# A change to a kernel

A Trainium2 kernel in Tile for eight cores. Each change is traced through the code before it is run; then its result is given, and at the end why.

## The inputs

From the reference program:

~~~python
kernel_name = 'mk_flamingo_gated_d1_seqx_r8_82ab09'
~~~

The reference program's inputs, by name, type and shape, before any split over the cores:

~~~text
x: bfloat16 [8, 128, 256]
ctx_2048: bfloat16 [8, 128, 256]
g_xattn: bfloat16 [1]
g_ffn: bfloat16 [1]
L0_xattn_Wq: bfloat16 [128, 128]
L0_xattn_bq: bfloat16 [128]
L0_xattn_Wk: bfloat16 [128, 128]
L0_xattn_bk: bfloat16 [128]
L0_xattn_Wv: bfloat16 [128, 128]
L0_xattn_bv: bfloat16 [128]
L0_xattn_Wo: bfloat16 [128, 128]
L0_xattn_bo: bfloat16 [128]
L0_ffn_w_router: bfloat16 [256, 32]
L0_ffn_corr_bias: bfloat16 [32]
L0_ffn_gate_w: bfloat16 [32, 256, 176]
L0_ffn_up_w: bfloat16 [32, 256, 176]
L0_ffn_down_w: bfloat16 [32, 176, 256]
L0_ffn_sh_gate_w: bfloat16 [256, 352]
L0_ffn_sh_up_w: bfloat16 [256, 352]
L0_ffn_sh_down_w: bfloat16 [352, 256]
~~~

## The kernel

This version passes the check below.

~~~python
import numpy as np
from concourse import bass, mybir
from concourse.libnrt import (
    PhysicalAddress,
    get_dma_mask_from_physical,
    logical_to_physical_core_id,
)
from concourse.masks import make_identity
BF = mybir.dt.bfloat16
F32 = mybir.dt.float32
ACT = mybir.ActivationFunctionType
ALU = mybir.AluOpType
AX = mybir.AxisListType
PE, POOL = mybir.EngineType.PE, mybir.EngineType.Pool
B, C, T = 8, 128, 256
NH, KC = 16, 8
SCALE = 1.0 / np.sqrt(KC)
E, M = 32, 176
NG, EG = 4, 8
NJ = EG * M // 128
EPS = 1e-5
def input_shard_spec():
    core = ("core_a", "core_b", "hbm")
    return {"x": (core, None, None), "ctx_2048": (core, None, None)}
def kernel(tc, ins, outs):
    nc = tc.nc
    out = outs[0]
    with (
        nc.allow_non_contiguous_dma("bias columns"),
        tc.sbuf_pool(name="const", bufs=1) as const,
        tc.sbuf_pool(name="wts", bufs=1) as wts,
        tc.sbuf_pool(name="work", bufs=1) as work,
        tc.sbuf_pool(name="rot", bufs=3) as rot,
        tc.psum_pool(name="psb", bufs=5) as psb,
        tc.psum_pool(name="psm", bufs=2) as psm,
        tc.psum_pool(name="psa", bufs=1) as psa,
    ):
        nc.scalar.preload_act_table_set("natural_log_exp_and_others")
        eps_c = const.tile([128, 1], F32, name="eps_c")
        nc.gpsimd.memset(eps_c[:], EPS)
        x_sb = work.tile([128, T], BF, name="x_sb")
        c_sb = work.tile([128, T], BF, name="c_sb")
        w4 = work.tile([128, 4, 128], BF, name="w4")
        nc.sync.dma_start(out=x_sb[:], in_=ins["x"][0])
        nc.scalar.dma_start(out=c_sb[:], in_=ins["ctx_2048"][0])
        nc.sync.dma_start(out=w4[:, 0, :], in_=ins["L0_xattn_Wk"][:, :])
        nc.scalar.dma_start(out=w4[:, 1, :], in_=ins["L0_xattn_Wq"][:, :])
        nc.gpsimd.dma_start(out=w4[:, 2, :], in_=ins["L0_xattn_Wv"][:, :])
        nc.gpsimd.dma_start(out=w4[:, 3, :], in_=ins["L0_xattn_Wo"][:, :])
        bcol = work.tile([128, 4], BF, name="bcol")
        for i, nm in enumerate(("bk", "bq", "bv", "bo")):
            eng = (nc.sync, nc.scalar)[i % 2]
            eng.dma_start(out=bcol[:, i : i + 1], in_=ins["L0_xattn_" + nm][:, None])
        gts = work.tile([128, 2], BF, name="gts")
        nc.gpsimd.dma_start(out=gts[:, 0:1], in_=ins["g_xattn"][None, :].to_broadcast((128, 1)))
        nc.gpsimd.dma_start(out=gts[:, 1:2], in_=ins["g_ffn"][None, :].to_broadcast((128, 1)))
        cb_b = work.tile([128, E], BF, name="cb_b")
        nc.gpsimd.dma_start(out=cb_b[:], in_=ins["L0_ffn_corr_bias"][None, :].to_broadcast((128, E)))
        wr_b = work.tile([128, 2, E], BF, name="wr_b")
        nc.gpsimd.dma_start(out=wr_b[:], in_=ins["L0_ffn_w_router"].rearrange("(p k) e -> p k e", k=2))
        shg = wts.tile([128, 2, 352], BF, name="shg")
        shu = wts.tile([128, 2, 352], BF, name="shu")
        shd = wts.tile([88, 4, 256], BF, name="shd")
        nc.sync.dma_start(out=shg[:], in_=ins["L0_ffn_sh_gate_w"].rearrange("(p k) m -> p k m", k=2))
        nc.sync.dma_start(out=shu[:], in_=ins["L0_ffn_sh_up_w"].rearrange("(p k) m -> p k m", k=2))
        gw, uw, dw = [], [], []
        for g in range(NG):
            gw.append(wts.tile([128, 2, EG, M], BF, name=f"gw{g}"))
            uw.append(wts.tile([128, 2, EG, M], BF, name=f"uw{g}"))
            dw.append(wts.tile([128, NJ, 256], BF, name=f"dw{g}"))
        for g in range(NG):
            es = slice(g * EG, (g + 1) * EG)
            nc.sync.dma_start(out=gw[g][:], in_=ins["L0_ffn_gate_w"][es].rearrange("e (p k) m -> p k e m", k=2))
            nc.sync.dma_start(out=uw[g][:], in_=ins["L0_ffn_up_w"][es].rearrange("e (p k) m -> p k e m", k=2))
            if g == 0:
                nc.sync.dma_start(out=shd[:], in_=ins["L0_ffn_sh_down_w"].rearrange("(p j) h -> p j h", j=4))
            nc.sync.dma_start(
                out=dw[g][:],
                in_=ins["L0_ffn_down_w"][es].rearrange("e m h -> (e m) h").rearrange("(p j) h -> p j h", j=NJ),
            )
        ident = const.tile([128, 128], BF, name="ident")
        identf = const.tile([128, 128], F32, name="identf")
        make_identity(nc, ident[:])
        make_identity(nc, identf[:])
        mask = const.tile([128, 4], F32, name="mask")
        nc.vector.reduce_sum(
            out=mask[:], in_=ident[:].rearrange("p (i j r) -> p j i r", i=4, j=4, r=8), axis=AX.XY
        )
        bkm = const.tile([128, 4], F32, name="bkm")
        nc.vector.tensor_scalar(out=bkm[:], in0=mask[:], scalar1=bcol[:, 0:1], scalar2=None, op0=ALU.mult)
        tg = const.tile([128, 2], F32, name="tg")
        nc.scalar.activation(tg[:], gts[:], ACT.Exp, scale=2.0)
        nc.vector.tensor_scalar(out=tg[:], in0=tg[:], scalar1=1.0, scalar2=None, op0=ALU.add)
        nc.vector.reciprocal(out=tg[:], in_=tg[:])
        nc.vector.tensor_scalar(out=tg[:], in0=tg[:], scalar1=-2.0, scalar2=1.0, op0=ALU.mult, op1=ALU.add)
        def layernorm_stats(src, nm):
            st = work.tile([128, 6], F32, name=nm + "st")
            mv = work.tile([128, 2], F32, name=nm + "mv")
            rs = work.tile([128, 1], F32, name=nm + "rs")
            nc.vector.bn_stats(out=st[:], in_=src)
            nc.vector.bn_aggr(out=mv[:], in_=st[:])
            nc.scalar.activation(rs[:], mv[:, 1:2], ACT.Ln, bias=eps_c[:])
            nc.scalar.activation(rs[:], rs[:], ACT.Exp, scale=-0.5)
            return mv, rs
        mv1, rs1 = layernorm_stats(x_sb[:], "l1")
        xn = work.tile([128, T], BF, name="xn")
        nc.vector.tensor_scalar(
            out=xn[:], in0=x_sb[:], scalar1=mv1[:, 0:1], scalar2=rs1[:], op0=ALU.subtract, op1=ALU.mult
        )
        wT_ps = psm.tile([128, 4, 128], BF, name="wT_ps", tag="m")
        wT = work.tile([128, 4, 128], BF, name="wT")
        for i in range(4):
            nc.tensor.transpose(wT_ps[:, i, :], w4[:, i, :], ident[:])
        nc.vector.tensor_copy(out=wT[:, 0:2, :], in_=wT_ps[:, 0:2, :])
        nc.scalar.copy(out=wT[:, 2:4, :], in_=wT_ps[:, 2:4, :])
        k_ps = psm.tile([128, T], F32, name="k_ps", tag="m")
        nc.tensor.matmul(k_ps[:], wT[:, 0, :], c_sb[:], start=True, stop=True)
        km = work.tile([128, 4, T], BF, name="km")
        for j in range(4):
            nc.scalar.activation(
                km[:, j, :], k_ps[:], ACT.Identity, scale=mask[:, j : j + 1], bias=bkm[:, j : j + 1]
            )
        q_ps = psm.tile([128, T], F32, name="q_ps", tag="m")
        nc.tensor.matmul(q_ps[:], wT[:, 1, :], xn[:], start=True, stop=True)
        q = work.tile([128, T], BF, name="q")
        nc.vector.tensor_scalar(out=q[:], in0=q_ps[:], scalar1=bcol[:, 1:2], scalar2=None, op0=ALU.add)
        va = work.tile([128, 2, NH, KC + 1], BF, name="va")
        nc.gpsimd.memset(va[:], 1.0)
        v_ps = psm.tile([128, 2, 128], F32, name="v_ps", tag="m")
        for s in range(2):
            nc.tensor.matmul(v_ps[:, s, :], c_sb[:, s * 128 : (s + 1) * 128], wT[:, 2, :], start=True, stop=True)
        for s in range(2):
            nc.vector.tensor_copy(
                out=va[:, s, :, 0:KC], in_=v_ps[:, s, :].rearrange("p (h k) -> p h k", h=NH)
            )
        bo_ps = psm.tile([128, 1], F32, name="bo_ps", tag="m")
        nc.tensor.matmul(bo_ps[:], wT[:, 3, :], bcol[:, 2:3], start=True, stop=True)
        boe = work.tile([128, 1], F32, name="boe")
        nc.vector.tensor_scalar(
            out=boe[:], in0=bo_ps[:], scalar1=bcol[:, 3:4], scalar2=None, op0=ALU.add
        )
        boe2 = work.tile([128, 1], F32, name="boe2")
        nc.vector.tensor_tensor(out=boe2[:], in0=boe[:], in1=tg[:, 0:1], op=ALU.mult)
        xb = work.tile([128, T], F32, name="xb")
        nc.vector.tensor_scalar(out=xb[:], in0=x_sb[:], scalar1=boe2[:], scalar2=None, op0=ALU.add)
        pT = work.tile([128, 2, NH, T], BF, name="pT")
        o_ps = psa.tile([128, 2, NH, KC + 1], F32, name="o_ps", tag="acc")
        for jp in range(2):
            for s in range(2):
                for i in range(4):
                    sc = psb.tile([128, 2, T], F32, name="sc", tag="b")
                    for jj in range(2):
                        j = jp * 2 + jj
                        nc.tensor.matmul(
                            sc[:, jj, :],
                            km[32 * i : 32 * i + 32, j, s * 128 : (s + 1) * 128],
                            q[32 * i : 32 * i + 32, :],
                            start=True,
                            stop=True,
                        )
                    h0 = 4 * i + 2 * jp
                    nc.scalar.activation(pT[:, s, h0 : h0 + 2, :], sc[:], ACT.Exp, scale=float(SCALE))
            for i in range(4):
                for h in range(4 * i + 2 * jp, 4 * i + 2 * jp + 2):
                    for tt in range(2):
                        for s in range(2):
                            nc.tensor.matmul(
                                o_ps[:, tt, h, :],
                                pT[:, s, h, tt * 128 : (tt + 1) * 128],
                                va[:, s, h, :],
                                start=(s == 0),
                                stop=(s == 1),
                            )
        rec = work.tile([128, 2, NH], F32, name="rec")
        nc.vector.reciprocal(out=rec[:], in_=o_ps[:, :, :, KC])
        o_sb = work.tile([128, 2, NH, KC], BF, name="o_sb")
        for tt in range(2):
            nc.vector.tensor_tensor(
                out=o_sb[:, tt], in0=o_ps[:, tt, :, 0:KC],
                in1=rec[:, tt, :, None].to_broadcast((128, NH, KC)), op=ALU.mult,
            )
        oT_ps = psm.tile([128, 2, 128], BF, name="oT_ps", tag="m")
        for tt in range(2):
            nc.tensor.transpose(oT_ps[:, tt, :], o_sb[:, tt].rearrange("p h k -> p (h k)"), ident[:])
        oT = work.tile([128, T], BF, name="oT")
        nc.vector.tensor_copy(out=oT[:], in_=oT_ps[:].rearrange("p a b -> p (a b)"))
        wo_ps = psm.tile([128, T], F32, name="wo_ps", tag="m")
        nc.tensor.matmul(wo_ps[:], wT[:, 3, :], oT[:], start=True, stop=True)
        x2 = work.tile([128, T], F32, name="x2")
        nc.vector.scalar_tensor_tensor(
            out=x2[:], in0=wo_ps[:], scalar=tg[:, 0:1], in1=xb[:], op0=ALU.mult, op1=ALU.add
        )
        mv2, rs2 = layernorm_stats(x2[:], "l2")
        xf = work.tile([128, T], F32, name="xf")
        nc.vector.tensor_scalar(
            out=xf[:], in0=x2[:], scalar1=mv2[:, 0:1], scalar2=rs2[:], op0=ALU.subtract, op1=ALU.mult
        )
        xT_ps = psm.tile([128, 2, 128], F32, name="xT_ps", tag="m")
        for k in range(2):
            nc.tensor.transpose(xT_ps[:, k, :], xf[:].rearrange("p (h k) -> p k h", k=2)[:, k, :], identf[:])
        xT = work.tile([128, 2, 128], BF, name="xT")
        xTf = work.tile([128, 2, 128], F32, name="xTf")
        nc.scalar.copy(out=xT[:], in_=xT_ps[:])
        nc.vector.tensor_copy(out=xTf[:], in_=xT_ps[:])
        wr = work.tile([128, 2, E], F32, name="wr")
        nc.gpsimd.tensor_copy(out=wr[:], in_=wr_b[:])
        cbp = work.tile([128, E], F32, name="cbp")
        nc.gpsimd.tensor_scalar(out=cbp[:], in0=cb_b[:], scalar1=0.5, scalar2=None, op0=ALU.add)
        lg_ps = psm.tile([128, E], F32, name="lg_ps", tag="m")
        for k in range(2):
            nc.tensor.matmul(lg_ps[:], xTf[:, k, :], wr[:, k, :], start=(k == 0), stop=(k == 1))
        th = work.tile([128, E], F32, name="th")
        nc.scalar.activation(th[:], lg_ps[:], ACT.Tanh, scale=0.5)
        sfc = work.tile([128, E], F32, name="sfc")
        nc.vector.scalar_tensor_tensor(
            out=sfc[:], in0=th[:], scalar=0.5, in1=cbp[:], op0=ALU.mult, op1=ALU.add
        )
        sig = work.tile([128, E], F32, name="sig")
        nc.gpsimd.tensor_scalar(out=sig[:], in0=th[:], scalar1=0.5, scalar2=0.5, op0=ALU.mult, op1=ALU.add)
        f = sfc[:].rearrange("p (g e) -> p g e", e=4)
        ps = work.tile([128, 8, 6], F32, name="ps")
        nc.vector.tensor_tensor(out=ps[:, :, 0:3], in0=f[:, :, 0:3], in1=f[:, :, 1:4], op=ALU.add)
        nc.vector.tensor_tensor(out=ps[:, :, 3:5], in0=f[:, :, 0:2], in1=f[:, :, 2:4], op=ALU.add)
        nc.vector.tensor_tensor(out=ps[:, :, 5:6], in0=f[:, :, 0:1], in1=f[:, :, 3:4], op=ALU.add)
        gs = work.tile([128, 8], F32, name="gs")
        nc.vector.reduce_max(out=gs[:], in_=ps[:], axis=AX.X)
        g8 = work.tile([128, 8], F32, name="g8")
        nc.vector.max(out=g8[:], in_=gs[:])
        pen = work.tile([128, 8], F32, name="pen")
        nc.vector.tensor_scalar(
            out=pen[:], in0=gs[:], scalar1=g8[:, 3:4], scalar2=-1e30, op0=ALU.is_lt, op1=ALU.mult
        )
        mk = work.tile([128, E], F32, name="mk")
        nc.vector.tensor_tensor(
            out=mk[:].rearrange("p (g e) -> p g e", e=4), in0=f, in1=pen[:, :, None].to_broadcast((128, 8, 4)), op=ALU.add
        )
        m8 = work.tile([128, 8], F32, name="m8")
        nc.vector.max(out=m8[:], in_=mk[:])
        comb = work.tile([128, E, 16], BF, name="comb")
        nc.vector.scalar_tensor_tensor(
            out=comb[:],
            in0=mk[:, :, None].to_broadcast((128, E, 16)),
            scalar=m8[:, 5:6],
            in1=sig[:, :, None].to_broadcast((128, E, 16)),
            op0=ALU.is_ge,
            op1=ALU.mult,
        )
        cb_ps = psm.tile([128, NG, 128], BF, name="cb_ps", tag="m")
        for g in range(NG):
            nc.tensor.transpose(
                cb_ps[:, g, :], comb[:].rearrange("p e r -> p (e r)")[:, g * 128 : (g + 1) * 128], ident[:]
            )
        cb = work.tile([128, NG, 128], BF, name="cb")
        nc.vector.tensor_copy(out=cb[:], in_=cb_ps[:])
        y_ps = psa.tile([128, T], F32, name="y_ps", tag="acc")
        n_down = [0]
        total = 4 + NG * NJ
        def batch(js, np_, lhs_g, lhs_u, rhs_d, cbg):
            n = len(js)
            g_ps = psb.tile([128, 4, 128], F32, name="g_ps", tag="b")
            u_ps = psb.tile([128, 4, 128], F32, name="u_ps", tag="b")
            for ps_, lhs in ((g_ps, lhs_g), (u_ps, lhs_u)):
                for a, j in enumerate(js):
                    for k in range(2):
                        nc.tensor.matmul(ps_[:np_, a, :], lhs(k, j), xT[:, k, :], start=(k == 0), stop=(k == 1))
            sg = rot.tile([128, 4, 128], BF, name="sg")
            nc.scalar.activation(sg[:np_, :n], g_ps[:np_, :n], ACT.Silu)
            hh = rot.tile([128, 4, 128], BF, name="hh")
            nc.vector.tensor_tensor(out=hh[:np_, :n], in0=u_ps[:np_, :n], in1=sg[:np_, :n], op=ALU.mult)
            if cbg is not None:
                h2 = rot.tile([128, 4, 128], BF, name="h2")
                nc.vector.tensor_tensor(
                    out=h2[:, :n], in0=hh[:, :n], in1=cbg[:, None, :].to_broadcast((128, n, 128)), op=ALU.mult
                )
                hh = h2
            def down():
                for a, j in enumerate(js):
                    nc.tensor.matmul(
                        y_ps[:], hh[:np_, a, :], rhs_d(j), start=(n_down[0] == 0), stop=(n_down[0] == total - 1)
                    )
                    n_down[0] += 1
            return down
        pend = []
        pend.append(
            batch(
                range(4), 88,
                lambda k, j: shg[:, k, :].rearrange("p (q j) -> p j q", j=4)[:, j, :],
                lambda k, j: shu[:, k, :].rearrange("p (q j) -> p j q", j=4)[:, j, :],
                lambda j: shd[:, j, :], None,
            )
        )
        for g in range(NG):
            for js in (range(0, 4), range(4, 8), range(8, 11)):
                pend.append(
                    batch(
                        js, 128,
                        lambda k, j, g=g: gw[g][:, k].rearrange("p e (q j) -> p j (e q)", j=NJ)[:, j],
                        lambda k, j, g=g: uw[g][:, k].rearrange("p e (q j) -> p j (e q)", j=NJ)[:, j],
                        lambda j, g=g: dw[g][:, j, :], cb[:, g, :],
                    )
                )
                if len(pend) > 2:
                    pend.pop(0)()
        for d in pend:
            d()
        y = work.tile([128, T], BF, name="y")
        nc.vector.scalar_tensor_tensor(
            out=y[:], in0=y_ps[:], scalar=tg[:, 1:2], in1=x2[:], op0=ALU.mult, op1=ALU.add
        )
        every = work.tile([128, B, T], BF, name="every")
        nc.gpsimd.memset(every[:], 0.0)
        with tc.collective(replica_groups=[list(range(8))], shared_outs=[every[:]], sems=1) as cc:
            (recv,) = cc.sems
            for arm in tc.SwitchCoreId([POOL], n=256):
                rank = arm.logical % 8
                lg0 = arm.logical - rank
                par = arm.node_id_4 & 1
                src = arm.pa.phys
                dst = logical_to_physical_core_id(lg0, par, trn_type="TRN2")
                pa = PhysicalAddress.from_phys(dst, node_id=arm.node_id_4)
                if rank:
                    cc.remote_dma(
                        every[:, rank, :], y[:], remote_sem=recv, pid=pa.pnc, routing_id=pa.rid,
                        dma_engine_mask=get_dma_mask_from_physical(src, dst),
                    )
                else:
                    inc = sum(
                        bin(
                            get_dma_mask_from_physical(
                                logical_to_physical_core_id(lg0 + r, par, trn_type="TRN2"), dst
                            )
                        ).count("1")
                        for r in range(1, 8)
                    )
                    cc.wait_entry_barrier(synchronizes=[every[:]])
                    cc.wait_inc(recv, inc, acquire=[every[:]])
        nc.scalar.dma_start(out=out[0], in_=y[:])
        nc.sync.dma_start(out=out[1:8].rearrange("b c t -> c b t"), in_=every[:, 1:8, :])
~~~

## The check

Each version is built for the chip and then run in the instruction-level simulator with its race detector on. The run must end, and the outputs must be finite and agree with the reference within bounds. A version can fail by a data race, a semaphore race, a deadlock, NaN or inf, wrong values, a read of memory that it has not written, or a refusal by the build. The simulator fills memory that was never written with NaN and refuses most reads of bytes that still belong to an earlier tile. Tile gives a tile its slot at its first write; tiles of one tag take their slots in the order in which the code first writes them, while other ready work may be reordered; a deadlock over slots is found when the kernel is built. The race detector takes semaphore waits and drains, with what follows from them, as order. Queue order serves between TensorE's matmuls and transposes, except in the row-tile case below; on another engine it does not order a compute instruction's write after an earlier compute instruction's read, whatever the distance. It also counts as data races, when nothing orders them, two engines on one PSUM bank and 32-partition quadrant, reads included; two matmuls from different row tiles of one tiling mode into one bank and quadrant; and two Pool instructions in which different Q7 cores both read or both write the same 16 partitions, the cores being counted from each operand's start partition. A wait on an engine's compute instruction covers its earlier compute instructions. Most reads of SBUF or PSUM bytes last written under another tensor's name are refused, padding included.

## Change 1, to the kernel above

~~~diff
--- before.py
+++ after.py
@@ -8,10 +8,13 @@
 from concourse.masks import make_identity
 BF = mybir.dt.bfloat16
 F32 = mybir.dt.float32
+F16 = mybir.dt.float16
+I32 = mybir.dt.int32
 ACT = mybir.ActivationFunctionType
 ALU = mybir.AluOpType
 AX = mybir.AxisListType
-PE, POOL = mybir.EngineType.PE, mybir.EngineType.Pool
+ET = mybir.EngineType
+PE, POOL = ET.PE, ET.Pool
 B, C, T = 8, 128, 256
 NH, KC = 16, 8
 SCALE = 1.0 / np.sqrt(KC)
@@ -22,78 +25,114 @@
 def input_shard_spec():
     core = ("core_a", "core_b", "hbm")
     return {"x": (core, None, None), "ctx_2048": (core, None, None)}
+def softmax_true_max(nc, work, rot, psb, psm, ident, q, km, va, o_ps):
+    for tt in range(2):
+        ts = slice(tt * 128, (tt + 1) * 128)
+        for h in range(NH):
+            i, j = h // 4, h % 4
+            rows = slice(32 * i, 32 * i + 32)
+            f_ps = psb.tile([128, T], F32, name="f_ps", tag="b")
+            nc.tensor.matmul(f_ps[:], q[rows, ts], km[rows, j, :], start=True, stop=True)
+            nm = rot.tile([128, 1], F32, name="nm")
+            nc.vector.reduce_max(out=nm[:], in_=f_ps[:], axis=AX.X)
+            nc.vector.tensor_scalar(out=nm[:], in0=nm[:], scalar1=-float(SCALE), scalar2=None, op0=ALU.mult)
+            fp = rot.tile([128, T], BF, name="fp")
+            nc.scalar.activation(fp[:], f_ps[:], ACT.Exp, scale=float(SCALE), bias=nm[:])
+            ft_ps = psm.tile([128, 2, 128], BF, name="ft_ps", tag="m")
+            ft = rot.tile([128, 2, 128], BF, name="ft")
+            for s in range(2):
+                nc.tensor.transpose(ft_ps[:, s, :], fp[:, s * 128 : (s + 1) * 128], ident[:])
+            nc.vector.tensor_copy(out=ft[:], in_=ft_ps[:])
+            for s in range(2):
+                nc.tensor.matmul(o_ps[:, tt, h, :], ft[:, s, :], va[:, s, h, :], start=(s == 0), stop=(s == 1))
 def kernel(tc, ins, outs):
     nc = tc.nc
     out = outs[0]
+    A = "L0_xattn_"
+    F = "L0_ffn_"
     with (
         nc.allow_non_contiguous_dma("bias columns"),
         tc.sbuf_pool(name="const", bufs=1) as const,
         tc.sbuf_pool(name="wts", bufs=1) as wts,
         tc.sbuf_pool(name="work", bufs=1) as work,
-        tc.sbuf_pool(name="rot", bufs=3) as rot,
+        tc.sbuf_pool(name="rot", bufs=6) as rot,
         tc.psum_pool(name="psb", bufs=5) as psb,
         tc.psum_pool(name="psm", bufs=2) as psm,
         tc.psum_pool(name="psa", bufs=1) as psa,
+        tc.manual_schedule(engines={ET.PE, ET.Activation, ET.DVE, ET.Pool, ET.SP}),
     ):
         nc.scalar.preload_act_table_set("natural_log_exp_and_others")
-        eps_c = const.tile([128, 1], F32, name="eps_c")
-        nc.gpsimd.memset(eps_c[:], EPS)
         x_sb = work.tile([128, T], BF, name="x_sb")
         c_sb = work.tile([128, T], BF, name="c_sb")
         w4 = work.tile([128, 4, 128], BF, name="w4")
-        nc.sync.dma_start(out=x_sb[:], in_=ins["x"][0])
-        nc.scalar.dma_start(out=c_sb[:], in_=ins["ctx_2048"][0])
-        nc.sync.dma_start(out=w4[:, 0, :], in_=ins["L0_xattn_Wk"][:, :])
-        nc.scalar.dma_start(out=w4[:, 1, :], in_=ins["L0_xattn_Wq"][:, :])
-        nc.gpsimd.dma_start(out=w4[:, 2, :], in_=ins["L0_xattn_Wv"][:, :])
-        nc.gpsimd.dma_start(out=w4[:, 3, :], in_=ins["L0_xattn_Wo"][:, :])
         bcol = work.tile([128, 4], BF, name="bcol")
-        for i, nm in enumerate(("bk", "bq", "bv", "bo")):
-            eng = (nc.sync, nc.scalar)[i % 2]
-            eng.dma_start(out=bcol[:, i : i + 1], in_=ins["L0_xattn_" + nm][:, None])
         gts = work.tile([128, 2], BF, name="gts")
-        nc.gpsimd.dma_start(out=gts[:, 0:1], in_=ins["g_xattn"][None, :].to_broadcast((128, 1)))
-        nc.gpsimd.dma_start(out=gts[:, 1:2], in_=ins["g_ffn"][None, :].to_broadcast((128, 1)))
         cb_b = work.tile([128, E], BF, name="cb_b")
-        nc.gpsimd.dma_start(out=cb_b[:], in_=ins["L0_ffn_corr_bias"][None, :].to_broadcast((128, E)))
         wr_b = work.tile([128, 2, E], BF, name="wr_b")
-        nc.gpsimd.dma_start(out=wr_b[:], in_=ins["L0_ffn_w_router"].rearrange("(p k) e -> p k e", k=2))
         shg = wts.tile([128, 2, 352], BF, name="shg")
         shu = wts.tile([128, 2, 352], BF, name="shu")
-        shd = wts.tile([88, 4, 256], BF, name="shd")
-        nc.sync.dma_start(out=shg[:], in_=ins["L0_ffn_sh_gate_w"].rearrange("(p k) m -> p k m", k=2))
-        nc.sync.dma_start(out=shu[:], in_=ins["L0_ffn_sh_up_w"].rearrange("(p k) m -> p k m", k=2))
-        gw, uw, dw = [], [], []
+        shd = wts.tile([128, 3, 256], BF, name="shd")
+        gs_, us_, gw, uw, dw = [], [], [], [], []
         for g in range(NG):
+            gs_.append(wts.tile([128, EG, 2, M], BF, name=f"gs{g}"))
+            us_.append(wts.tile([128, EG, 2, M], BF, name=f"us{g}"))
             gw.append(wts.tile([128, 2, EG, M], BF, name=f"gw{g}"))
             uw.append(wts.tile([128, 2, EG, M], BF, name=f"uw{g}"))
             dw.append(wts.tile([128, NJ, 256], BF, name=f"dw{g}"))
-        for g in range(NG):
+        def load_gu(stage, g, nm):
             es = slice(g * EG, (g + 1) * EG)
-            nc.sync.dma_start(out=gw[g][:], in_=ins["L0_ffn_gate_w"][es].rearrange("e (p k) m -> p k e m", k=2))
-            nc.sync.dma_start(out=uw[g][:], in_=ins["L0_ffn_up_w"][es].rearrange("e (p k) m -> p k e m", k=2))
-            if g == 0:
-                nc.sync.dma_start(out=shd[:], in_=ins["L0_ffn_sh_down_w"].rearrange("(p j) h -> p j h", j=4))
+            nc.sync.dma_start(out=stage[g][:], in_=ins[F + nm][es].rearrange("e (p k) m -> p e k m", k=2))
+        def load_d(g):
+            es = slice(g * EG, (g + 1) * EG)
             nc.sync.dma_start(
                 out=dw[g][:],
-                in_=ins["L0_ffn_down_w"][es].rearrange("e m h -> (e m) h").rearrange("(p j) h -> p j h", j=NJ),
-            )
+                in_=ins[F + "down_w"][es].rearrange("e m h -> (e m) h").rearrange("(p j) h -> p j h", j=NJ),
+            )
+        nc.sync.dma_start(out=x_sb[:], in_=ins["x"][0])
+        nc.sync.dma_start(out=w4[:, 0, :], in_=ins[A + "Wk"][:, :])
+        nc.sync.dma_start(out=w4[:, 1, :], in_=ins[A + "Wq"][:, :])
+        nc.sync.dma_start(out=c_sb[:], in_=ins["ctx_2048"][0])
+        nc.sync.dma_start(out=w4[:, 2, :], in_=ins[A + "Wv"][:, :])
+        load_gu(gs_, 0, "gate_w")
+        nc.sync.dma_start(out=w4[:, 3, :], in_=ins[A + "Wo"][:, :])
+        nc.sync.dma_start(out=wr_b[:], in_=ins[F + "w_router"].rearrange("(p k) e -> p k e", k=2))
+        nc.sync.dma_start(out=cb_b[:], in_=ins[F + "corr_bias"][None, :].to_broadcast((128, E)))
+        nc.sync.dma_start(out=bcol[:, 2:3], in_=ins[A + "bv"][:, None])
+        nc.sync.dma_start(out=bcol[:, 3:4], in_=ins[A + "bo"][:, None])
+        load_gu(us_, 0, "up_w")
+        nc.sync.dma_start(out=shg[:], in_=ins[F + "sh_gate_w"].rearrange("(p k) m -> p k m", k=2))
+        nc.sync.dma_start(out=shu[:], in_=ins[F + "sh_up_w"].rearrange("(p k) m -> p k m", k=2))
+        nc.sync.dma_start(
+            out=shd[:, 0:2, :], in_=ins[F + "sh_down_w"][0:256].rearrange("(a p) h -> p a h", a=2)
+        )
+        nc.sync.dma_start(out=shd[:96, 2, :], in_=ins[F + "sh_down_w"][256:352])
+        for g in range(1, NG):
+            load_gu(gs_, g, "gate_w")
+            load_gu(us_, g, "up_w")
+            load_d(g - 1)
+        load_d(NG - 1)
+        nc.gpsimd.dma_start(out=bcol[:, 0:1], in_=ins[A + "bk"][:, None])
+        nc.gpsimd.dma_start(out=bcol[:, 1:2], in_=ins[A + "bq"][:, None])
         ident = const.tile([128, 128], BF, name="ident")
-        identf = const.tile([128, 128], F32, name="identf")
         make_identity(nc, ident[:])
-        make_identity(nc, identf[:])
+        nc.gpsimd.dma_start(out=gts[:, 0:1], in_=ins["g_xattn"][None, :].to_broadcast((128, 1)))
+        nc.gpsimd.dma_start(out=gts[:, 1:2], in_=ins["g_ffn"][None, :].to_broadcast((128, 1)))
+        every = work.tile([128, B, T], BF, name="every")
+        nc.gpsimd.memset(every[:], 0.0)
+        for g in range(NG):
+            nc.gpsimd.tensor_copy(out=gw[g][:].rearrange("p k e m -> p e k m"), in_=gs_[g][:])
+            nc.gpsimd.tensor_copy(out=uw[g][:].rearrange("p k e m -> p e k m"), in_=us_[g][:])
+        eps_c = const.tile([128, 1], F32, name="eps_c")
+        nc.vector.memset(eps_c[:], EPS)
+        va = work.tile([128, 2, NH, KC + 1], F16, name="va")
+        nc.vector.memset(va[:], 1.0)
+        safe = work.tile([NH, 2], BF, name="safe")
+        nc.vector.memset(safe[:], 1.0)
         mask = const.tile([128, 4], F32, name="mask")
         nc.vector.reduce_sum(
             out=mask[:], in_=ident[:].rearrange("p (i j r) -> p j i r", i=4, j=4, r=8), axis=AX.XY
         )
-        bkm = const.tile([128, 4], F32, name="bkm")
-        nc.vector.tensor_scalar(out=bkm[:], in0=mask[:], scalar1=bcol[:, 0:1], scalar2=None, op0=ALU.mult)
-        tg = const.tile([128, 2], F32, name="tg")
-        nc.scalar.activation(tg[:], gts[:], ACT.Exp, scale=2.0)
-        nc.vector.tensor_scalar(out=tg[:], in0=tg[:], scalar1=1.0, scalar2=None, op0=ALU.add)
-        nc.vector.reciprocal(out=tg[:], in_=tg[:])
-        nc.vector.tensor_scalar(out=tg[:], in0=tg[:], scalar1=-2.0, scalar2=1.0, op0=ALU.mult, op1=ALU.add)
-        def layernorm_stats(src, nm):
+        def ln_stats(src, nm):
             st = work.tile([128, 6], F32, name=nm + "st")
             mv = work.tile([128, 2], F32, name=nm + "mv")
             rs = work.tile([128, 1], F32, name=nm + "rs")
@@ -102,121 +141,218 @@
             nc.scalar.activation(rs[:], mv[:, 1:2], ACT.Ln, bias=eps_c[:])
             nc.scalar.activation(rs[:], rs[:], ACT.Exp, scale=-0.5)
             return mv, rs
-        mv1, rs1 = layernorm_stats(x_sb[:], "l1")
-        xn = work.tile([128, T], BF, name="xn")
+        mv1, rs1 = ln_stats(x_sb[:], "l1")
+        wT = work.tile([128, 4, 128], BF, name="wT")
+        def w_transpose(i):
+            w_ps = psb.tile([128, 128], BF, name="w_ps", tag="b")
+            nc.tensor.transpose(w_ps[:], w4[:, i, :], ident[:])
+            return w_ps
+        wk_ps = w_transpose(0)
+        nc.vector.tensor_copy(out=wT[:, 0, :], in_=wk_ps[:])
+        bkq = work.tile([128, 2], F32, name="bkq")
+        nc.vector.tensor_copy(out=bkq[:], in_=bcol[:, 0:2])
+        k_ps = psm.tile([128, T], F32, name="k_ps", tag="m")
+        nc.tensor.matmul(k_ps[:], wT[:, 0, :], c_sb[:], start=True, stop=True)
+        xn = work.tile([128, T], F16, name="xn")
         nc.vector.tensor_scalar(
             out=xn[:], in0=x_sb[:], scalar1=mv1[:, 0:1], scalar2=rs1[:], op0=ALU.subtract, op1=ALU.mult
         )
-        wT_ps = psm.tile([128, 4, 128], BF, name="wT_ps", tag="m")
-        wT = work.tile([128, 4, 128], BF, name="wT")
-        for i in range(4):
-            nc.tensor.transpose(wT_ps[:, i, :], w4[:, i, :], ident[:])
-        nc.vector.tensor_copy(out=wT[:, 0:2, :], in_=wT_ps[:, 0:2, :])
-        nc.scalar.copy(out=wT[:, 2:4, :], in_=wT_ps[:, 2:4, :])
-        k_ps = psm.tile([128, T], F32, name="k_ps", tag="m")
-        nc.tensor.matmul(k_ps[:], wT[:, 0, :], c_sb[:], start=True, stop=True)
-        km = work.tile([128, 4, T], BF, name="km")
-        for j in range(4):
-            nc.scalar.activation(
-                km[:, j, :], k_ps[:], ACT.Identity, scale=mask[:, j : j + 1], bias=bkm[:, j : j + 1]
-            )
+        wq_ps = w_transpose(1)
+        nc.vector.tensor_copy(out=wT[:, 1, :], in_=wq_ps[:])
         q_ps = psm.tile([128, T], F32, name="q_ps", tag="m")
         nc.tensor.matmul(q_ps[:], wT[:, 1, :], xn[:], start=True, stop=True)
-        q = work.tile([128, T], BF, name="q")
-        nc.vector.tensor_scalar(out=q[:], in0=q_ps[:], scalar1=bcol[:, 1:2], scalar2=None, op0=ALU.add)
-        va = work.tile([128, 2, NH, KC + 1], BF, name="va")
-        nc.gpsimd.memset(va[:], 1.0)
+        kk = work.tile([128, T], F16, name="kk")
+        nc.scalar.activation(kk[:], k_ps[:], ACT.Identity, bias=bkq[:, 0:1])
+        q = work.tile([128, T], F16, name="q")
+        nc.scalar.activation(q[:], q_ps[:], ACT.Identity, bias=bkq[:, 1:2])
+        km = work.tile([128, 4, T], F16, name="km")
+        for j in range(4):
+            nc.vector.tensor_scalar(
+                out=km[:, j, :], in0=kk[:], scalar1=mask[:, j : j + 1], scalar2=None, op0=ALU.mult
+            )
+        pT = work.tile([128, 2, NH, T], BF, name="pT")
+        o_ps = psa.tile([128, 2, NH, KC + 1], F32, name="o_ps", tag="acc")
+        def scores(jp, s, i):
+            sc = psb.tile([128, 2, T], F32, name="sc", tag="b")
+            for jj in range(2):
+                nc.tensor.matmul(
+                    sc[:, jj, :],
+                    km[32 * i : 32 * i + 32, jp * 2 + jj, s * 128 : (s + 1) * 128],
+                    q[32 * i : 32 * i + 32, :],
+                    start=True,
+                    stop=True,
+                )
+            h0 = 4 * i + 2 * jp
+            nc.scalar.activation(pT[:, s, h0 : h0 + 2, :], sc[:], ACT.Exp, scale=float(SCALE))
+        def pv(jp, i):
+            for h in range(4 * i + 2 * jp, 4 * i + 2 * jp + 2):
+                for tt in range(2):
+                    for s in range(2):
+                        nc.tensor.matmul(
+                            o_ps[:, tt, h, :],
+                            pT[:, s, h, tt * 128 : (tt + 1) * 128],
+                            va[:, s, h, :],
+                            start=(s == 0),
+                            stop=(s == 1),
+                        )
+        for i in range(4):
+            scores(0, 0, i)
+        wv_ps = w_transpose(2)
+        nc.vector.tensor_copy(out=wT[:, 2, :], in_=wv_ps[:])
         v_ps = psm.tile([128, 2, 128], F32, name="v_ps", tag="m")
         for s in range(2):
             nc.tensor.matmul(v_ps[:, s, :], c_sb[:, s * 128 : (s + 1) * 128], wT[:, 2, :], start=True, stop=True)
         for s in range(2):
-            nc.vector.tensor_copy(
-                out=va[:, s, :, 0:KC], in_=v_ps[:, s, :].rearrange("p (h k) -> p h k", h=NH)
-            )
+            nc.vector.tensor_copy(out=va[:, s, :, 0:KC], in_=v_ps[:, s, :].rearrange("p (h k) -> p h k", h=NH))
+        for i in range(4):
+            scores(0, 1, i)
+        hb = const.tile([128, NH], BF, name="hb")
+        nc.vector.reduce_max(out=hb[:], in_=ident[:].rearrange("p (h r) -> p h r", r=KC), axis=AX.X)
+        sq = work.tile([128, 2, T], BF, name="sq")
+        nc.vector.tensor_tensor(out=sq[:, 0, :], in0=q[:], in1=q[:], op=ALU.mult)
+        nc.vector.tensor_tensor(out=sq[:, 1, :], in0=kk[:], in1=kk[:], op=ALU.mult)
+        n_ps = psm.tile([NH, 2, T], F32, name="n_ps", tag="m")
+        nc.tensor.matmul(n_ps[:], hb[:], sq[:], start=True, stop=True)
+        nmax = work.tile([NH, 2], F32, name="nmax")
+        nc.vector.reduce_max(out=nmax[:], in_=n_ps[:], axis=AX.X)
+        nc.vector.tensor_scalar(
+            out=safe[:, 0:1], in0=nmax[:, 0:1], scalar1=nmax[:, 1:2], scalar2=float((60.0 / SCALE) ** 2),
+            op0=ALU.mult, op1=ALU.is_le,
+        )
+        for i in range(4):
+            scores(1, 0, i)
+            pv(0, i)
+        c_ps = psm.tile([1, 1], F32, name="c_ps", tag="m")
+        nc.tensor.matmul(c_ps[:], safe[:, 0:1], safe[:, 1:2], start=True, stop=True)
+        safe_i = work.tile([1, 1], I32, name="safe_i")
+        nc.vector.tensor_copy(out=safe_i[:], in_=c_ps[:])
+        tg = const.tile([128, 2], F32, name="tg")
+        nc.scalar.activation(tg[:], gts[:], ACT.Exp, scale=2.0)
+        nc.vector.tensor_scalar(out=tg[:], in0=tg[:], scalar1=1.0, scalar2=None, op0=ALU.add)
+        nc.vector.reciprocal(out=tg[:], in_=tg[:])
+        nc.vector.tensor_scalar(out=tg[:], in0=tg[:], scalar1=-2.0, scalar2=1.0, op0=ALU.mult, op1=ALU.add)
+        for i in range(4):
+            scores(1, 1, i)
+        wo_ps = w_transpose(3)
+        nc.vector.tensor_copy(out=wT[:, 3, :], in_=wo_ps[:])
         bo_ps = psm.tile([128, 1], F32, name="bo_ps", tag="m")
         nc.tensor.matmul(bo_ps[:], wT[:, 3, :], bcol[:, 2:3], start=True, stop=True)
         boe = work.tile([128, 1], F32, name="boe")
-        nc.vector.tensor_scalar(
-            out=boe[:], in0=bo_ps[:], scalar1=bcol[:, 3:4], scalar2=None, op0=ALU.add
-        )
+        nc.vector.tensor_scalar(out=boe[:], in0=bo_ps[:], scalar1=bcol[:, 3:4], scalar2=None, op0=ALU.add)
         boe2 = work.tile([128, 1], F32, name="boe2")
         nc.vector.tensor_tensor(out=boe2[:], in0=boe[:], in1=tg[:, 0:1], op=ALU.mult)
         xb = work.tile([128, T], F32, name="xb")
         nc.vector.tensor_scalar(out=xb[:], in0=x_sb[:], scalar1=boe2[:], scalar2=None, op0=ALU.add)
-        pT = work.tile([128, 2, NH, T], BF, name="pT")
-        o_ps = psa.tile([128, 2, NH, KC + 1], F32, name="o_ps", tag="acc")
-        for jp in range(2):
-            for s in range(2):
-                for i in range(4):
-                    sc = psb.tile([128, 2, T], F32, name="sc", tag="b")
-                    for jj in range(2):
-                        j = jp * 2 + jj
-                        nc.tensor.matmul(
-                            sc[:, jj, :],
-                            km[32 * i : 32 * i + 32, j, s * 128 : (s + 1) * 128],
-                            q[32 * i : 32 * i + 32, :],
-                            start=True,
-                            stop=True,
-                        )
-                    h0 = 4 * i + 2 * jp
-                    nc.scalar.activation(pT[:, s, h0 : h0 + 2, :], sc[:], ACT.Exp, scale=float(SCALE))
-            for i in range(4):
-                for h in range(4 * i + 2 * jp, 4 * i + 2 * jp + 2):
-                    for tt in range(2):
-                        for s in range(2):
-                            nc.tensor.matmul(
-                                o_ps[:, tt, h, :],
-                                pT[:, s, h, tt * 128 : (tt + 1) * 128],
-                                va[:, s, h, :],
-                                start=(s == 0),
-                                stop=(s == 1),
-                            )
+        identf = const.tile([128, 128], F32, name="identf")
+        nc.vector.tensor_copy(out=identf[:], in_=ident[:])
+        identh = const.tile([128, 128], F16, name="identh")
+        nc.vector.tensor_copy(out=identh[:], in_=ident[:])
+        cbp = work.tile([128, E], F32, name="cbp")
+        nc.vector.tensor_scalar(out=cbp[:], in0=cb_b[:], scalar1=0.5, scalar2=None, op0=ALU.add)
+        x2_ps = psm.tile([128, T], F32, name="x2_ps", tag="m")
+        nc.tensor.matmul(x2_ps[:], identf[:], xb[:], start=True, stop=False)
+        cnt = nc.values_load(
+            safe_i[0:1, 0:1], engines=[ET.PE, ET.Activation, ET.DVE], min_val=0, max_val=16
+        )
+        for i in range(4):
+            pv(1, i)
+        with tc.If(cnt < 16, preferred_fallthrough_block=False):
+            softmax_true_max(nc, work, rot, psb, psm, ident, q, km, va, o_ps)
         rec = work.tile([128, 2, NH], F32, name="rec")
         nc.vector.reciprocal(out=rec[:], in_=o_ps[:, :, :, KC])
-        o_sb = work.tile([128, 2, NH, KC], BF, name="o_sb")
+        o_sb = work.tile([128, 2, NH, KC], F16, name="o_sb")
+        oT_ps = psb.tile([128, 2, 128], F16, name="oT_ps", tag="b")
         for tt in range(2):
+            nc.vector.scalar_tensor_tensor(
+                out=o_sb[:, tt], in0=o_ps[:, tt, :, 0:KC], scalar=tg[:, 0:1],
+                in1=rec[:, tt, :, None].to_broadcast((128, NH, KC)), op0=ALU.mult, op1=ALU.mult,
+            )
+            nc.tensor.transpose(oT_ps[:, tt, :], o_sb[:, tt].rearrange("p h k -> p (h k)"), identh[:])
+        oT = work.tile([128, T], F16, name="oT")
+        nc.vector.tensor_copy(out=oT[:], in_=oT_ps[:].rearrange("p a b -> p (a b)"))
+        nc.tensor.matmul(x2_ps[:], wT[:, 3, :], oT[:], start=False, stop=True)
+        mv2, rs2 = ln_stats(x2_ps[:], "l2")
+        warm = work.tile([128, 1], F32, name="warm")
+        nc.scalar.activation(warm[:], rs2[:], ACT.Silu)
+        xf = work.tile([128, T], F16, name="xf")
+        nc.vector.tensor_scalar(
+            out=xf[:], in0=x2_ps[:], scalar1=mv2[:, 0:1], scalar2=rs2[:], op0=ALU.subtract, op1=ALU.mult
+        )
+        xT_ps = psb.tile([128, 2, 128], F16, name="xT_ps", tag="b")
+        for k in range(2):
+            nc.tensor.transpose(xT_ps[:, k, :], xf[:].rearrange("p (h k) -> p k h", k=2)[:, k, :], identh[:])
+        xT = work.tile([128, 2, 128], F16, name="xT")
+        nc.vector.tensor_copy(out=xT[:], in_=xT_ps[:])
+        y_ps = psa.tile([128, T], F32, name="y_ps", tag="acc")
+        n_down = [0]
+        total = 3 + NG * NJ
+        def gu(js, widths, lhs_g, lhs_u):
+            n = len(js)
+            g_ps = psb.tile([128, 4, 128], F32, name="g_ps", tag="b")
+            u_ps = psb.tile([128, 4, 128], F32, name="u_ps", tag="b")
+            for ps_, lhs in ((g_ps, lhs_g), (u_ps, lhs_u)):
+                for a, j in enumerate(js):
+                    for k in range(2):
+                        nc.tensor.matmul(
+                            ps_[: widths[a], a, :], lhs(k, j), xT[:, k, :], start=(k == 0), stop=(k == 1)
+                        )
+            sg = rot.tile([128, 4, 128], BF, name="sg")
+            hh = rot.tile([128, 4, 128], BF, name="hh")
+            def full(w0):
+                spans, a = [], 0
+                while a < n:
+                    b = a
+                    while b < n and widths[b] == widths[a]:
+                        b += 1
+                    spans.append((widths[a], slice(a, b)))
+                    a = b
+                return spans
+            for w, sl in full(0):
+                nc.scalar.activation(sg[:w, sl], g_ps[:w, sl], ACT.Silu)
+            def mul():
+                for w, sl in full(0):
+                    nc.vector.tensor_tensor(out=hh[:w, sl], in0=u_ps[:w, sl], in1=sg[:w, sl], op=ALU.mult)
+                return hh
+            return mul
+        def comb_mul(hh, n, g):
+            h2 = rot.tile([128, 4, 128], BF, name="h2")
             nc.vector.tensor_tensor(
-                out=o_sb[:, tt], in0=o_ps[:, tt, :, 0:KC],
-                in1=rec[:, tt, :, None].to_broadcast((128, NH, KC)), op=ALU.mult,
-            )
-        oT_ps = psm.tile([128, 2, 128], BF, name="oT_ps", tag="m")
-        for tt in range(2):
-            nc.tensor.transpose(oT_ps[:, tt, :], o_sb[:, tt].rearrange("p h k -> p (h k)"), ident[:])
-        oT = work.tile([128, T], BF, name="oT")
-        nc.vector.tensor_copy(out=oT[:], in_=oT_ps[:].rearrange("p a b -> p (a b)"))
-        wo_ps = psm.tile([128, T], F32, name="wo_ps", tag="m")
-        nc.tensor.matmul(wo_ps[:], wT[:, 3, :], oT[:], start=True, stop=True)
-        x2 = work.tile([128, T], F32, name="x2")
-        nc.vector.scalar_tensor_tensor(
-            out=x2[:], in0=wo_ps[:], scalar=tg[:, 0:1], in1=xb[:], op0=ALU.mult, op1=ALU.add
-        )
-        mv2, rs2 = layernorm_stats(x2[:], "l2")
-        xf = work.tile([128, T], F32, name="xf")
-        nc.vector.tensor_scalar(
-            out=xf[:], in0=x2[:], scalar1=mv2[:, 0:1], scalar2=rs2[:], op0=ALU.subtract, op1=ALU.mult
-        )
-        xT_ps = psm.tile([128, 2, 128], F32, name="xT_ps", tag="m")
-        for k in range(2):
-            nc.tensor.transpose(xT_ps[:, k, :], xf[:].rearrange("p (h k) -> p k h", k=2)[:, k, :], identf[:])
-        xT = work.tile([128, 2, 128], BF, name="xT")
-        xTf = work.tile([128, 2, 128], F32, name="xTf")
-        nc.scalar.copy(out=xT[:], in_=xT_ps[:])
-        nc.vector.tensor_copy(out=xTf[:], in_=xT_ps[:])
-        wr = work.tile([128, 2, E], F32, name="wr")
-        nc.gpsimd.tensor_copy(out=wr[:], in_=wr_b[:])
-        cbp = work.tile([128, E], F32, name="cbp")
-        nc.gpsimd.tensor_scalar(out=cbp[:], in0=cb_b[:], scalar1=0.5, scalar2=None, op0=ALU.add)
+                out=h2[:, :n], in0=hh[:, :n], in1=cb[:, g, None, :].to_broadcast((128, n, 128)), op=ALU.mult
+            )
+            return h2
+        def down(hh, js, widths, rhs):
+            for a, j in enumerate(js):
+                nc.tensor.matmul(
+                    y_ps[:], hh[: widths[a], a, :], rhs(j), start=(n_down[0] == 0), stop=(n_down[0] == total - 1)
+                )
+                n_down[0] += 1
+        W4 = [128] * 4
+        batches = [(g, js) for g in range(NG) for js in (range(0, 4), range(4, 8), range(8, 11))]
+        def routed_gu(b):
+            g, js = batches[b]
+            return gu(
+                js, W4,
+                lambda k, j: gw[g][:, k].rearrange("p e (q j) -> p j (e q)", j=NJ)[:, j],
+                lambda k, j: uw[g][:, k].rearrange("p e (q j) -> p j (e q)", j=NJ)[:, j],
+            )
+        def routed_down(b, h2):
+            g, js = batches[b]
+            down(h2, js, W4, lambda j: dw[g][:, j, :])
         lg_ps = psm.tile([128, E], F32, name="lg_ps", tag="m")
         for k in range(2):
-            nc.tensor.matmul(lg_ps[:], xTf[:, k, :], wr[:, k, :], start=(k == 0), stop=(k == 1))
+            nc.tensor.matmul(lg_ps[:], xT[:, k, :], wr_b[:, k, :], start=(k == 0), stop=(k == 1))
         th = work.tile([128, E], F32, name="th")
         nc.scalar.activation(th[:], lg_ps[:], ACT.Tanh, scale=0.5)
+        sh_w = [128, 128, 96]
+        sh_mul = gu(
+            range(3), sh_w,
+            lambda k, j: shg[:, k, j * 128 : j * 128 + sh_w[j]],
+            lambda k, j: shu[:, k, j * 128 : j * 128 + sh_w[j]],
+        )
         sfc = work.tile([128, E], F32, name="sfc")
-        nc.vector.scalar_tensor_tensor(
-            out=sfc[:], in0=th[:], scalar=0.5, in1=cbp[:], op0=ALU.mult, op1=ALU.add
-        )
+        nc.vector.scalar_tensor_tensor(out=sfc[:], in0=th[:], scalar=0.5, in1=cbp[:], op0=ALU.mult, op1=ALU.add)
         sig = work.tile([128, E], F32, name="sig")
-        nc.gpsimd.tensor_scalar(out=sig[:], in0=th[:], scalar1=0.5, scalar2=0.5, op0=ALU.mult, op1=ALU.add)
+        nc.vector.tensor_scalar(out=sig[:], in0=th[:], scalar1=0.5, scalar2=0.5, op0=ALU.mult, op1=ALU.add)
         f = sfc[:].rearrange("p (g e) -> p g e", e=4)
         ps = work.tile([128, 8, 6], F32, name="ps")
         nc.vector.tensor_tensor(out=ps[:, :, 0:3], in0=f[:, :, 0:3], in1=f[:, :, 1:4], op=ALU.add)
@@ -224,6 +360,8 @@
         nc.vector.tensor_tensor(out=ps[:, :, 5:6], in0=f[:, :, 0:1], in1=f[:, :, 3:4], op=ALU.add)
         gs = work.tile([128, 8], F32, name="gs")
         nc.vector.reduce_max(out=gs[:], in_=ps[:], axis=AX.X)
+        muls = [routed_gu(0)]
+        sh_h = sh_mul()
         g8 = work.tile([128, 8], F32, name="g8")
         nc.vector.max(out=g8[:], in_=gs[:])
         pen = work.tile([128, 8], F32, name="pen")
@@ -232,10 +370,14 @@
         )
         mk = work.tile([128, E], F32, name="mk")
         nc.vector.tensor_tensor(
-            out=mk[:].rearrange("p (g e) -> p g e", e=4), in0=f, in1=pen[:, :, None].to_broadcast((128, 8, 4)), op=ALU.add
+            out=mk[:].rearrange("p (g e) -> p g e", e=4), in0=f, in1=pen[:, :, None].to_broadcast((128, 8, 4)),
+            op=ALU.add,
         )
         m8 = work.tile([128, 8], F32, name="m8")
         nc.vector.max(out=m8[:], in_=mk[:])
+        hs = [muls[0]()]
+        muls.append(routed_gu(1))
+        down(sh_h, range(3), sh_w, lambda j: shd[: sh_w[j], j, :])
         comb = work.tile([128, E, 16], BF, name="comb")
         nc.vector.scalar_tensor_tensor(
             out=comb[:],
@@ -245,6 +387,10 @@
             op0=ALU.is_ge,
             op1=ALU.mult,
         )
+        x2 = work.tile([128, T], F32, name="x2")
+        nc.scalar.copy(out=x2[:], in_=x2_ps[:])
+        hs.append(muls[1]())
+        muls.append(routed_gu(2))
         cb_ps = psm.tile([128, NG, 128], BF, name="cb_ps", tag="m")
         for g in range(NG):
             nc.tensor.transpose(
@@ -252,63 +398,25 @@
             )
         cb = work.tile([128, NG, 128], BF, name="cb")
         nc.vector.tensor_copy(out=cb[:], in_=cb_ps[:])
-        y_ps = psa.tile([128, T], F32, name="y_ps", tag="acc")
-        n_down = [0]
-        total = 4 + NG * NJ
-        def batch(js, np_, lhs_g, lhs_u, rhs_d, cbg):
-            n = len(js)
-            g_ps = psb.tile([128, 4, 128], F32, name="g_ps", tag="b")
-            u_ps = psb.tile([128, 4, 128], F32, name="u_ps", tag="b")
-            for ps_, lhs in ((g_ps, lhs_g), (u_ps, lhs_u)):
-                for a, j in enumerate(js):
-                    for k in range(2):
-                        nc.tensor.matmul(ps_[:np_, a, :], lhs(k, j), xT[:, k, :], start=(k == 0), stop=(k == 1))
-            sg = rot.tile([128, 4, 128], BF, name="sg")
-            nc.scalar.activation(sg[:np_, :n], g_ps[:np_, :n], ACT.Silu)
-            hh = rot.tile([128, 4, 128], BF, name="hh")
-            nc.vector.tensor_tensor(out=hh[:np_, :n], in0=u_ps[:np_, :n], in1=sg[:np_, :n], op=ALU.mult)
-            if cbg is not None:
-                h2 = rot.tile([128, 4, 128], BF, name="h2")
-                nc.vector.tensor_tensor(
-                    out=h2[:, :n], in0=hh[:, :n], in1=cbg[:, None, :].to_broadcast((128, n, 128)), op=ALU.mult
-                )
-                hh = h2
-            def down():
-                for a, j in enumerate(js):
-                    nc.tensor.matmul(
-                        y_ps[:], hh[:np_, a, :], rhs_d(j), start=(n_down[0] == 0), stop=(n_down[0] == total - 1)
-                    )
-                    n_down[0] += 1
-            return down
-        pend = []
-        pend.append(
-            batch(
-                range(4), 88,
-                lambda k, j: shg[:, k, :].rearrange("p (q j) -> p j q", j=4)[:, j, :],
-                lambda k, j: shu[:, k, :].rearrange("p (q j) -> p j q", j=4)[:, j, :],
-                lambda j: shd[:, j, :], None,
-            )
-        )
-        for g in range(NG):
-            for js in (range(0, 4), range(4, 8), range(8, 11)):
-                pend.append(
-                    batch(
-                        js, 128,
-                        lambda k, j, g=g: gw[g][:, k].rearrange("p e (q j) -> p j (e q)", j=NJ)[:, j],
-                        lambda k, j, g=g: uw[g][:, k].rearrange("p e (q j) -> p j (e q)", j=NJ)[:, j],
-                        lambda j, g=g: dw[g][:, j, :], cb[:, g, :],
-                    )
-                )
-                if len(pend) > 2:
-                    pend.pop(0)()
-        for d in pend:
-            d()
+        hs.append(muls[2]())
+        h2s = [comb_mul(hs[b], len(batches[b][1]), batches[b][0]) for b in range(3)]
+        LAG = 2
+        nb = len(batches)
+        done = 0
+        for b in range(3, nb):
+            m = routed_gu(b)
+            h = m()
+            h2s.append(comb_mul(h, len(batches[b][1]), batches[b][0]))
+            while done <= b - LAG:
+                routed_down(done, h2s[done])
+                done += 1
+        while done < nb:
+            routed_down(done, h2s[done])
+            done += 1
         y = work.tile([128, T], BF, name="y")
         nc.vector.scalar_tensor_tensor(
             out=y[:], in0=y_ps[:], scalar=tg[:, 1:2], in1=x2[:], op0=ALU.mult, op1=ALU.add
         )
-        every = work.tile([128, B, T], BF, name="every")
-        nc.gpsimd.memset(every[:], 0.0)
         with tc.collective(replica_groups=[list(range(8))], shared_outs=[every[:]], sems=1) as cc:
             (recv,) = cc.sems
             for arm in tc.SwitchCoreId([POOL], n=256):
~~~

### Trace

1. The hunks, in order.
   - Imports: adds F16, I32 and ET.
   - Helper: `softmax_true_max` is new. It uses psb tag "b" (`f_ps`), psm tag "m" (`ft_ps`) and rot tags nm, fp and ft, and it writes `o_ps`.
   - Pools: rot goes from 3 to 6 buffers, and `tc.manual_schedule` covers five engines.
   - Loads: most move to `nc.sync`. gate/up are staged in `gs_`/`us_`, then copied by Pool to `gw`/`uw`. `shd` becomes [128, 3, 256].
   - Pool: the memset of `every` moves early.
   - Attention: F16 operands, separate weight transposes under tag "b", a norm bound in `n_ps`, a count in `c_ps`, `values_load`, and an If around the fallback.
   - Residual: accumulates in `x2_ps`.
   - Router: takes F16 `xT` and BF `wr_b`.
   - FFN: `gu`, `comb_mul` and `down` are written in a hand-made order, and `total = 3 + NG * NJ`.

2. Staging. `gs_[g]` is [128, 8, 2, 176] BF, which is 5632 bytes per partition. Sixteen such tiles make 90112 bytes, and `dw` adds 22528. With `pT` at 16384 and rot near 25 KiB, the sum stays far under the roughly 208 KiB usable. The DMA fills p e k m in full. The copy reads `gs_[g][:]` and writes `gw` through the view "p k e m -> p e k m", so index (p,k,e,m) receives (p,e,k,m). All Pool operands start at partition 0, so each core keeps its own 16 partitions.

3. Shared expert. `shd[:, 0:2, :]` takes rows a·128+p, and `shd[:96, 2, :]` takes 256..351. The lhs slices `j * 128 : j * 128 + sh_w[j]` give hidden units in the same order. Does anything read rows 96..127 of the third block? `full` yields spans (128, 0:2) and (96, 2:3), and `down` uses `hh[: widths[a], a, :]` against `shd[: sh_w[j], j, :]`. Unwritten rows are never read. Downs number 3 + 44 = 47 = `total`, so start and stop each fall once.

4. First writers. `ident` is made by Pool before DVE's `mask` and `hb`. `eps_c`, `va` and `safe` are memset by DVE. `bkq` copies `bcol[:, 0:2]`, loaded by Pool's queue. `wr_b` and `cb_b` are loaded by sync. `identf` and `identh` are copied from `ident` before use. Tile makes the waits.

5. Program order up to the scores, since every engine now keeps it. PE: transpose 0, `k_ps`, transpose 1, `q_ps`. DVE: stats, copy of wk, `bkq`, `xn`, copy of wq. ACT: Ln, Exp, `kk`, `q`. `xn` needs `rs1`, which ACT makes before `kk`; `kk` needs `k_ps` and `bkq`. No cycle appears. Four `sc` tiles and `wv_ps` fill the five "b" slots at most, and ACT's exps and DVE's copy of `wv_ps` free them without needing later PE work.

6. Row tiles. Each `sc` holds matmuls of one i only, and a slot returns only after ACT has read it. Two row tiles therefore never meet in one bank. In the fallback each `f_ps` has one matmul, and its readers are DVE and then ACT, ordered by `bias=nm[:]`.

7. psm slots, two of them: `k_ps`, `q_ps`, `v_ps`, `n_ps`, `c_ps`, `bo_ps`, `x2_ps`, then `lg_ps`, `cb_ps`. `x2_ps` lives from the `identf` matmul to `nc.scalar.copy(out=x2[:], in_=x2_ps[:])`. Can 32 `ft_ps` tiles starve inside the If? `bo_ps` is freed by the `boe` read. Each `ft_ps` is freed by its `tensor_copy`, so one slot suffices if slots come from the free ones. A strict ring would have the second `ft_ps` waiting on `x2_ps`; allocation is from a free pool, so that does not follow. `cb_ps` can take the slot that Tanh frees.

8. `x2_ps` group. `start=True, stop=False` on `identf`×`xb` (both F32), then `start=False, stop=True` with `wT[:, 3, :]`×`oT`. The Trainium skill's PSUM page says a first_mm matmul clears the bits of its bank over the quadrants written. Does another start hit that bank in between? `pv(1, i)` writes `o_ps` in psa, the fallback writes other tiles, and live tiles do not share banks. The sum survives. Its value is xb + Wo·(tg·o), with `scalar=tg[:, 0:1]` applied in `o_sb`, equal to the old x2.

9. `o_ps` groups. For each (tt, h), s=0 then s=1 follow directly, so a later start that clears the bank's bits cuts no open sum. The fallback restarts every group before any read of `o_ps`.

10. The guard. `hb` marks head h = p // 8. `n_ps` is [16, 2, 256] F32, exactly 2048 bytes, one bank. The condition max|q|²·max|k|² ≤ (60/SCALE)² bounds each scaled score by 60, and e^60 fits BF and F32. `c_ps` sums sixteen values of 0 or 1, so `max_val=16` holds. `cnt` is loaded on PE, Activation and DVE, the only engines in the If. How the builder lowers `values_load` and If under manual scheduling is not printed.

11. FFN slots under "b". Shared takes two and batch 0 two. Batch 1 takes the fifth and the shared `g_ps` slot, which ACT's Silu frees. Batch 2 needs batch 0's, freed by then. DVE's `cb` copy waits for the transposes, which PE issues after batch 2's matmuls; those need nothing behind that copy. In the loop at b=3, `m()` frees the pair, h2 number 4 is made, then downs 0 and 1 run. At b=4 down 2 runs, and the last trip b=11 reaches down 9. At most four h2 tiles are live against 6 buffers, and hh peaks at three.

12. Removed orders. `y_ps` takes psa's only bank after `rec` and `o_sb` have read `o_ps`; its first matmul is `down(sh_h...)`, well after. `x2_ps` is read by DVE for statistics and `xf`, and later by ACT. The same bank on two engines would collide, but Tile serializes same-bank pairs within a tensor.

13. Legality. Each DVE instruction has at most one PSUM tensor: `o_sb` takes `o_ps` with `rec` in SBUF, and `y` takes `y_ps` with `x2` in SBUF. 16-bit transposes write tiles of the input dtype: `oT_ps` and `xT_ps` F16 with `identh`, `w_ps` BF. Matmuls mix BF and F16 (`pT` with `va`, `gw` with `xT`). The Trainium skill does not say whether that mix is refused; no printed line makes it illegal, and neither operand is 4-byte.

14. Values. The router now rounds its input to F16, about 2^-12 relative, against weights that were BF already. A near tie may flip, but the earlier BF rounding of q, k and o, now mostly F16, was coarser. `sig` and `sfc` keep their formulas.

15. Collective. `every` is zeroed on Pool long before the entry barrier, and nothing between writes it. The barrier, `remote_dma` and `wait_inc` lines are unchanged.

16. Weighing. No certain fault was met. The riskiest places are the If with tiles from shared pools and the long-lived `x2_ps`. The latter is closed by the free-pool slot and the `boe` read that frees `bo_ps`. Residual doubt lies with a build refusal of the mixed dtypes or of the branch, then a slot cycle. The forecast is a pass.

Verdict before the run: it passes the check (chance of passing: 75 in 100).

### Result

The version deadlocked.

~~~text
concourse.bass_interp.DeadlockException: Deadlock detected!
Tile ft_ps_428 (needed by I-420, BassTileConditionalBlock from kernel.py::259) is waiting for a slot of tag 'm' of pool 'psm' (bufs=2); only 1 of that tag's slots is held (by x2_ps_374), but this control-flow block can't start until as many are free as its body uses.
If the tiles on a line above must be live at the same time, raise bufs= for their tag or give some of them another tag.
Core 0, ins I-870, InstReciprocal from kernel.py::262 deadlocked waiting for instruction I-532, InstMatmult from kernel.py::47 to complete in instruction I-870
Core 0, ins I-870, InstReciprocal from kernel.py::262 deadlocked waiting for instruction I-658, InstMatmult from kernel.py::47 to complete in instruction I-870
Core 0, ins I-870, InstReciprocal from kernel.py::262 deadlocked waiting for instruction I-798, InstMatmult fr
~~~

## Trying a fix

The message says that the If block from `kernel.py::259` (I-420) waits on tag 'm' of 'psm' for `ft_ps_428`. The block starts only when as many slots are free as its body uses. The helper writes 32 `ft_ps` tiles, so with bufs=2 it needs both. `x2_ps_374` holds one: the `identf` matmul fills it before the If, and its closing matmul and last read follow the join. Step 7 argued that one free slot suffices, which does not hold for a block. The reciprocal I-870 at line 262 then waits on the helper's `o_ps` matmuls at line 47; the rest is cut. The added `ft_ps` line under "m" set it off. No tile held across the If may share the body's tags. Tag "b" satisfies this, and moving `ft_ps` there keeps the early residual seed.

~~~diff
--- before.py
+++ after.py
@@ -39,5 +39,5 @@
             fp = rot.tile([128, T], BF, name="fp")
             nc.scalar.activation(fp[:], f_ps[:], ACT.Exp, scale=float(SCALE), bias=nm[:])
-            ft_ps = psm.tile([128, 2, 128], BF, name="ft_ps", tag="m")
+            ft_ps = psb.tile([128, 2, 128], BF, name="ft_ps", tag="b")
             ft = rot.tile([128, 2, 128], BF, name="ft")
             for s in range(2):
~~~

The body now takes PSUM slots only from "b". All `sc` tiles and the last `w_ps` have their final readers before the If, while `oT_ps` comes after, so all five slots can be free. Inside, `f_ps` and `ft_ps` alternate and each is released by its own iteration; 512 bytes fit the bank, and no PSUM is added. The risk is a fault after the join that the deadlock hid, such as a race or a value. A pass is likely. Chance of passing: 82 in 100.

The patched version passed the check.

The run confirms that the block can start once `ft_ps` leaves "m", and that no second fault showed in the check. The patch cures the fault. The try's sentence that no tile held across the If may share the body's tags is stricter than the rule: such a tile may share a tag as long as the slots left free are as many as the body uses. It gives up the fallback's separate PSUM slots: `f_ps` and `ft_ps` now share the five of "b". The output does not show whether the fallback's body ran, and the patched version was not run on a chip.

## Why change 1 failed

The rule that decides the case is in the message: a control-flow block "can't start until as many are free as its body uses". A tile that the block does not use counts against it when it keeps a slot of the body's tag from before the block until after it.

Before the change nothing in PSUM could meet this rule. The kernel had no `If` around the softmax, and its `wo_ps` held one closed matmul, written after `o_ps` was read and freed by the line that makes `x2`. The change brought the branch and the long-lived accumulator together.

On a chip. The build stops while the instructions are being ordered, so no program exists and nothing reaches a chip.

The trace in hindsight. Step 7 asked the right question, "Can 32 `ft_ps` tiles starve inside the If?", but answered it as if the body were straight-line code that takes slots one by one. It never asked what the branch needs free at its start. The description of `If` as scheduled as a discrete unit pointed at the block's whole demand; the exact rule of free slots at entry comes from the message.

Step 16 repeated the error in naming the free-pool slot as what closes `x2_ps`; its leftover doubt about a slot cycle was the actual fault.

Step 10 named the engines of the If, but left the branch's effect on slots unexamined.

To carry over. When a change puts tile allocations inside an `If`, count per tag the slots that the body uses against those left by tiles live across the branch that the body does not use, because the block needs its slots before it starts.
